# A change to a kernel

A Trainium2 kernel in raw Bass. Each change is traced through the code before it is run; then its result is given, and at the end why.

## The inputs

From the reference program:

~~~python
kernel_name = 'mk_dlrm_tower_d1_rec_r8_937e51'
~~~

The reference program's inputs, by name, type and shape:

~~~text
r_dense_features: float32 [512, 128]
ids: int32 [512, 26]
tbl_0: float32 [1250, 128]
tbl_1: float32 [1000, 128]
tbl_2: float32 [1250, 128]
tbl_3: float32 [125000, 128]
tbl_4: float32 [12500, 128]
tbl_5: float32 [1250, 128]
tbl_6: float32 [1000, 128]
tbl_7: float32 [1000, 128]
tbl_8: float32 [12500, 128]
tbl_9: float32 [12500, 128]
tbl_10: float32 [1000, 128]
tbl_11: float32 [1250, 128]
tbl_12: float32 [12500, 128]
tbl_13: float32 [1000, 128]
tbl_14: float32 [12500, 128]
tbl_15: float32 [1000, 128]
tbl_16: float32 [1000, 128]
tbl_17: float32 [1250, 128]
tbl_18: float32 [12500, 128]
tbl_19: float32 [12500, 128]
tbl_20: float32 [1250, 128]
tbl_21: float32 [1000, 128]
tbl_22: float32 [1000, 128]
tbl_23: float32 [12500, 128]
tbl_24: float32 [1000, 128]
tbl_25: float32 [1000, 128]
W_top1: float32 [607, 512]
b_top1: float32 [512]
W_top2: float32 [512, 256]
b_top2: float32 [256]
W_top3: float32 [256, 1]
~~~

## The kernel

This version passes the check below.

~~~python
from contextlib import ExitStack
import numpy as np
import concourse.bass as bass
from concourse import mybir
ALU = mybir.AluOpType
ACT = mybir.ActivationFunctionType
F32 = mybir.dt.float32
F32R = mybir.dt.float32r
I32 = mybir.dt.int32
U32 = mybir.dt.uint32
P = 128
BATCH, DIM, TABLES = 512, 128, 26
TILES = BATCH // P
FEATURES = TABLES + 1
H1, H2 = 512, 256
ROWS = [1250, 1000, 1250, 125000, 12500, 1250, 1000, 1000, 12500, 12500, 1000, 1250, 12500,
        1000, 12500, 1000, 1000, 1250, 12500, 12500, 1250, 1000, 1000, 12500, 1000, 1000]
ONEHOT = [1, 6, 7, 10, 13, 15, 16, 21]
GATHERED = [t for t in range(TABLES) if t not in ONEHOT]
NOH, NG = len(ONEHOT), len(GATHERED)
CHUNKS = 8
OH_P = ROWS[ONEHOT[0]] // CHUNKS
PARTS = 2
SLOT_FEATURE = [0] + [1 + t for t in ONEHOT] + [1 + t for t in GATHERED]
SLOTS = 32
REACH = FEATURES // 2
VECTORS = REACH + 1
QUADS = P // 4
UNITS = [(0, 12, 0), (12, 8, 1), (20, 12, 0)]
REGION_BANKS = [3, 2]
BLOCKS = 4
CLASSES = -(-VECTORS // BLOCKS)
SCALAR_MOVES = (2, 3)
GROUP = 4
GROUPS = [list(range(g, min(g + GROUP, NG))) for g in range(0, NG, GROUP)]
LANDED_BEFORE_NEXT = (1, 3)
RING = 3
WARM_UP = 24
HALVES = 2
def class_vectors(k):
    return min(BLOCKS, VECTORS - BLOCKS * k)
def block_partitions(r):
    return 32 * sum(class_vectors(k) > r for k in range(CLASSES))
def plan_steps():
    groups = [("group", t, g) for t in range(TILES) for g in range(len(GROUPS))]
    steps = [("offset", 0), ("prep", 0, 0), ("prep", 0, 1), ("offset", 1), ("prep", 1, 0), ("prep", 1, 1)]
    for i in range(NOH):
        ahead = [("offset", i + 2), ("prep", i + 2, 0), ("prep", i + 2, 1)] if i + 2 < NOH else []
        steps += ahead[0:2] + [("onehot", i)] + ahead[2:3]
        if i == 0:
            steps.append(("dense",))
        elif i <= 6:
            steps.append(groups.pop(0))
    def take(t, n):
        out = [x for x in groups[:n] if x[1] <= t]
        del groups[:len(out)]
        return out
    def layers(t):
        return [("layer1", t, 0), ("layer1", t, 1), ("layer2", t)]
    for t in range(TILES):
        mine = take(t, len(GROUPS))
        before = layers(t - 1) if t else []
        steps += mine + before[0:1] + [("gram", t, 0), ("gram", t, 1)] + (before[1:2] or take(t + 1, 1))
        steps += [("gram", t, 2)] + take(t + 1, 1) + (before[2:3] or take(t + 1, 2)) + take(t + 1, 1)
    return steps + layers(TILES - 1)
STEPS = plan_steps()
def plan_ring():
    number, emptied_by = {}, {}
    for s in STEPS:
        if s[0] not in ("offset", "prep", "gram"):
            number[s] = len(number)
            emptied_by[s] = "scalar"
            if s[0] == "layer2" or (s[0] == "layer1" and s[2] == 1) or (s[0] == "group" and s[1] and s[2] % 2):
                emptied_by[s] = "vector"
    return number, emptied_by
USE, EMPTIED_BY = plan_ring()
USES = sorted(USE, key=USE.get)
def emptied(engine, last_use):
    return sum(EMPTIED_BY[s] == engine for s in USES[:last_use + 1])
def build(nc, dense, ids_cols, ids_rows, tables, w_pairs, w_dense_a, w_dense_b, b1, w2, b2, w3, out):
    ctx = ExitStack()
    with ctx:
        def sb(name, shape, dt=F32):
            return ctx.enter_context(nc.sbuf_tensor(name, shape, dt))
        def sem(name):
            return ctx.enter_context(nc.semaphore(name))
        idx = sb("idx", [P, TILES * TABLES], I32)
        ids_bc = sb("ids_bc", [P, 4, BATCH], I32)
        row = sb("row", [P, 1])
        minus_row = sb("minus_row", [P, 1])
        ident = sb("ident", [P, P])
        dense_sb = sb("dense_sb", [P, TILES, DIM])
        gath = sb("gath", [P, 2, NG, DIM])
        xT = sb("xT", [P, TILES, QUADS, 4, SLOTS])
        table = sb("table", [P, 3, CHUNKS * DIM])
        parts = sb("parts", [P, 2, PARTS, CHUNKS * DIM], F32R)
        offset = sb("offset", [P, 3, BATCH])
        onehot = sb("onehot", [P, 2, CHUNKS, BATCH], F32R)
        overlaid = sb("overlaid", [P, REACH], I32)
        stage = sb("stage", [P, 2, 4, VECTORS, QUADS])
        pairs = sb("pairs", [P, 2, BLOCKS, P])
        wp = sb("wp", [P, BLOCKS, H1])
        wd = sb("wd", [P, 3, H1])
        denseT = sb("denseT", [P, BATCH])
        b1_sb = sb("b1_sb", [P, H1 // P])
        w2_sb = sb("w2_sb", [P, H1 // P, H2])
        b2_bc = sb("b2_bc", [P, H2])
        w3_bc = sb("w3_bc", [P, H2])
        h1T = sb("h1T", [P, 2, H1 // P, P])
        h2 = sb("h2", [P, H2])
        h2w = sb("h2w", [P, H2])
        y = sb("y", [P, TILES])
        bank = [ctx.enter_context(nc.psum_tensor(f"bank{i}", [P, 512], F32)) for i in range(RING)]
        gram = [ctx.enter_context(nc.psum_tensor(f"gram{i}", [P, 4 * banks, P], F32))
                for i, banks in enumerate(REGION_BANKS)]
        idx_loaded = sem("idx_loaded")
        ids_loaded = [sem(f"ids_loaded{i}") for i in range(NOH)]
        table_loaded = [sem(f"table_loaded{i}") for i in range(NOH)]
        dense_loaded = sem("dense_loaded")
        wd_loaded = sem("wd_loaded")
        wp_loaded = sem("wp_loaded")
        b1_loaded = sem("b1_loaded")
        w2_loaded = sem("w2_loaded")
        b2_loaded = sem("b2_loaded")
        w3_loaded = sem("w3_loaded")
        rows_in = [[sem(f"rows_in{p}_{g}") for g in range(len(GROUPS))] for p in range(2)]
        ident_zeroed = sem("ident_zeroed")
        ident_ready = sem("ident_ready")
        row_ready = sem("row_ready")
        minus_row_ready = sem("minus_row_ready")
        pads_zeroed = sem("pads_zeroed")
        wd_summed = sem("wd_summed")
        offset_ready = sem("offset_ready")
        onehots_ready = sem("onehots_ready")
        high_ready = sem("high_ready")
        parts_ready = sem("parts_ready")
        half_used = sem("half_used")
        bank_full = sem("bank_full")
        freed = {"scalar": sem("freed_by_scalar"), "vector": sem("freed_by_vector")}
        gram_full = sem("gram_full")
        base_copied = sem("base_copied")
        mask_filled = sem("mask_filled")
        mask_ready = sem("mask_ready")
        staged = sem("staged")
        moved = {"scalar": sem("moved_by_scalar"), "vector": sem("moved_by_vector")}
        denseT_copied = sem("denseT_copied")
        h2_biased = sem("h2_biased")
        y_ready = sem("y_ready")
        y_stored = sem("y_stored")
        block = ctx.enter_context(nc.Block())
        @block.sync
        def _(sp):
            sp.dma_start(idx[:], ids_cols).then_inc(idx_loaded, 16)
            def load_ids(i):
                if i >= 4:
                    sp.wait_ge(offset_ready, i - 3)
                sp.dma_start(ids_bc[0:OH_P, i % 4, :], ids_rows[i:i + 1, :].broadcast_to([OH_P, BATCH])
                             ).then_inc(ids_loaded[i], 16)
            def load_table(i):
                if i >= 3:
                    sp.wait_ge(parts_ready, HALVES * (i - 2))
                sp.dma_start(table[0:OH_P, i % 3, :],
                             tables[ONEHOT[i]].rearrange("(p c) d -> p (c d)", c=CHUNKS)
                             ).then_inc(table_loaded[i], 16)
            load_table(0)
            load_table(1)
            load_ids(1)
            load_table(2)
            load_ids(2)
            sp.dma_start(dense_sb[:], dense).then_inc(dense_loaded, 16)
            sp.dma_start(wd[:, 0, :], w_dense_a).then_inc(wd_loaded, 16)
            sp.dma_start(wd[:, 1, :], w_dense_b).then_inc(wd_loaded, 16)
            full = sum(block_partitions(r) == P for r in range(BLOCKS))
            last = block_partitions(BLOCKS - 1)
            sp.dma_start(wp[:, 0:full, :], w_pairs[:, 0:full, :]).then_inc(wp_loaded, 16)
            sp.dma_start(wp[0:last, full:BLOCKS, :], w_pairs[0:last, full:BLOCKS, :]).then_inc(wp_loaded, 16)
            for i in range(3, NOH):
                load_ids(i)
                load_table(i)
            sp.dma_start(b1_sb[:], b1).then_inc(b1_loaded, 16)
            sp.dma_start(w2_sb[:], w2).then_inc(w2_loaded, 16)
            sp.dma_start(b2_bc[:], b2.broadcast_to([P, H2])).then_inc(b2_loaded, 16)
            sp.dma_start(w3_bc[:], w3.broadcast_to([P, H2])).then_inc(w3_loaded, 16)
            for t in range(TILES):
                sp.wait_ge(y_ready, t + 1)
                sp.dma_start(out[t * P:(t + 1) * P, :], y[:, t:t + 1]).then_inc(y_stored, 16)
            sp.wait_ge(y_stored, 16 * TILES)
        @block.gpsimd
        def _(pool):
            nc.gpsimd.iota(row[:], [[0, 1]], base=0, channel_multiplier=CHUNKS,
                           allow_small_or_imprecise_dtypes=True).then_inc(row_ready, 1)
            nc.gpsimd.memset(ident[:], 0.0).then_inc(ident_zeroed, 1)
            pool.wait_ge(ident_zeroed, 1)
            nc.gpsimd.affine_select(out=ident[:], in_=ident[:], compare_op=ALU.not_equal, fill=1.0, base=0,
                                    pattern=[[-1, P]], channel_multiplier=1).then_inc(ident_ready, 1)
            for j in range(4):
                mask = overlaid[32 * j:32 * j + 32, :]
                nc.gpsimd.memset(mask, 1).then_inc(mask_filled, 1)
                pool.wait_ge(mask_filled, 3 * j + 1)
                nc.gpsimd.affine_select(out=mask, in_=mask, compare_op=ALU.is_gt, fill=0.0, base=0,
                                        pattern=[[-1, REACH]], channel_multiplier=1).then_inc(mask_filled, 1)
                pool.wait_ge(mask_filled, 3 * j + 2)
                nc.gpsimd.affine_select(out=mask, in_=mask, compare_op=ALU.is_ge, fill=0.0, base=REACH,
                                        pattern=[[1, REACH]], channel_multiplier=-1).then_inc(mask_filled, 1)
                pool.wait_ge(mask_filled, 3 * j + 3)
                pool.sem_inc(mask_ready, 1)
            pool.wait_ge(idx_loaded, 16)
            for t in range(TILES):
                for g, group in enumerate(GROUPS):
                    if t >= 2:
                        pool.wait_ge(bank_full, USE[("group", t - 2, g)] + 1)
                    for s in group:
                        nc.gpsimd.indirect_dma_start(
                            gath[:, t % 2, s, :], None, tables[GATHERED[s]],
                            bass.IndirectOffsetOnAxis(
                                idx[:, t * TABLES + GATHERED[s]:t * TABLES + GATHERED[s] + 1].bitcast(U32), 0),
                        ).then_inc(rows_in[t % 2][g], 16)
                    if g in LANDED_BEFORE_NEXT:
                        pool.wait_ge(rows_in[t % 2][g], 16 * len(group) * (t // 2 + 1))
        def unit_columns(s, first, n):
            _, t, u = s
            first_quad, quads, region = UNITS[u]
            return (stage[:, t % 2, :, 0:n, first_quad:first_quad + quads],
                    gram[region][:, 0:quads, 0:4 * FEATURES].rearrange("p q (j c) -> p j c q", j=4)[:, :, first:first + n, :])
        def moves(t, classes):
            for k in classes:
                for j in range(4):
                    n = class_vectors(k)
                    yield (pairs[32 * k:32 * k + 32, t % 2, 0:n, QUADS * j:QUADS * j + QUADS],
                           stage[32 * j:32 * j + 32, t % 2, j, BLOCKS * k:BLOCKS * k + n, :])
        def feature_bank(s):
            src = bank[USE[s] % RING]
            if s[0] == "dense":
                return (xT[:, :, :, :, 0].rearrange("p t q j -> p t j q"),
                        src[:].rearrange("p (t j q) -> p t j q", t=TILES, j=4))
            if s[0] == "onehot":
                return (xT[:, :, :, :, 1 + s[1]].rearrange("p t q j -> p t j q"),
                        src[:].rearrange("p (t j q) -> p t j q", t=TILES, j=4))
            _, t, g = s
            s0, n = 1 + NOH + GROUPS[g][0], len(GROUPS[g])
            return (xT[:, t, :, :, s0:s0 + n].rearrange("p q j s -> p s j q"),
                    src[:, 0:n * P].rearrange("p (s j q) -> p s j q", s=n, j=4))
        def hidden(s):
            _, t, half = s
            for n in range(H1 // P // HALVES):
                c = half * (H1 // P // HALVES) + n
                yield h1T[:, t % 2, c, :], bank[USE[s] % RING][:, n * P:(n + 1) * P], b1_sb[:, c:c + 1]
        @block.scalar
        def _(act):
            act.dma_start(ids_bc[0:OH_P, 0, :], ids_rows[0:1, :].broadcast_to([OH_P, BATCH])
                          ).then_inc(ids_loaded[0], 16)
            act.wait_ge(row_ready, 1)
            nc.scalar.activation(minus_row[:], row[:], ACT.Identity, scale=-1.0).then_inc(minus_row_ready, 1)
            act.wait_ge(minus_row_ready, 1)
            for s in STEPS:
                if s in USE and EMPTIED_BY[s] == "scalar":
                    act.wait_ge(bank_full, USE[s] + 1)
                if s[0] == "offset":
                    i = s[1]
                    act.wait_ge(ids_loaded[i], 16)
                    if i >= 3:
                        act.wait_ge(onehots_ready, HALVES * (i - 2))
                    nc.scalar.activation(offset[0:OH_P, i % 3, :], ids_bc[0:OH_P, i % 4, :], ACT.Identity,
                                         bias=minus_row[0:OH_P, :]).then_inc(offset_ready, 1)
                elif s[0] == "prep":
                    _, i, half = s
                    act.wait_ge(table_loaded[i], 16)
                    if i >= 2:
                        if half == 0:
                            act.wait_ge(half_used, i - 1)
                        else:
                            act.wait_ge(bank_full, USE[("onehot", i - 2)] + 1)
                    c = slice(half * CHUNKS * DIM // HALVES, (half + 1) * CHUNKS * DIM // HALVES)
                    nc.scalar.copy(parts[0:OH_P, i % 2, 0, c], table[0:OH_P, i % 3, c]).then_inc(high_ready, 1)
                elif s[0] == "gram":
                    n = len(UNITS) * s[1] + s[2]
                    act.wait_ge(gram_full, n + 1)
                    t, u = s[1:]
                    if t >= 2 and u == 0:
                        act.wait_ge(moved["vector"], t - 1)
                    dst, src = unit_columns(s, REACH, VECTORS)
                    nc.scalar.copy(dst, src).then_inc(base_copied, 1)
                    if u == len(UNITS) - 1:
                        if t >= 2:
                            act.wait_ge(bank_full, USE[("layer1", t - 2, 1)] + 1)
                        act.wait_ge(staged, n + 1)
                        for dst, src in moves(t, SCALAR_MOVES):
                            last = nc.scalar.copy(dst, src)
                        last.then_inc(moved["scalar"], 1)
                elif s[0] == "layer1" and EMPTIED_BY[s] == "scalar":
                    if s == ("layer1", 0, 0):
                        act.wait_ge(b1_loaded, 16)
                    if s[1] >= 2:
                        act.wait_ge(bank_full, USE[("layer2", s[1] - 2)] + 1)
                    for dst, src, bias in hidden(s):
                        last = nc.scalar.activation(dst, src, ACT.Relu, bias=bias)
                    last.then_inc(freed["scalar"], 1)
                elif s in USE and EMPTIED_BY[s] == "scalar":
                    if s[0] == "dense":
                        nc.scalar.copy(denseT[:], bank[USE[s] % RING][:]).then_inc(denseT_copied, 1)
                    dst, src = feature_bank(s)
                    nc.scalar.copy(dst, src).then_inc(freed["scalar"], 1)
        @block.vector
        def _(dve):
            nc.vector.memset(xT[:, :, :, :, FEATURES:SLOTS], 0.0).then_inc(pads_zeroed, 1)
            for s in STEPS:
                if s in USE and EMPTIED_BY[s] == "vector":
                    dve.wait_ge(bank_full, USE[s] + 1)
                if s[0] == "prep":
                    _, i, half = s
                    b = i % 2
                    if half == 0:
                        dve.wait_ge(offset_ready, i + 1)
                    if i >= 2:
                        if half == 0:
                            dve.wait_ge(half_used, i - 1)
                        else:
                            dve.wait_ge(bank_full, USE[("onehot", i - 2)] + 1)
                    for c in range(half * CHUNKS // HALVES, (half + 1) * CHUNKS // HALVES):
                        last = nc.vector.tensor_scalar(onehot[0:OH_P, b, c, :], offset[0:OH_P, i % 3, :], float(c),
                                                       None, ALU.is_equal)
                    last.then_inc(onehots_ready, 1)
                    dve.wait_ge(high_ready, HALVES * i + half + 1)
                    c = slice(half * CHUNKS * DIM // HALVES, (half + 1) * CHUNKS * DIM // HALVES)
                    nc.vector.tensor_tensor(parts[0:OH_P, b, 1, c], table[0:OH_P, i % 3, c],
                                            parts[0:OH_P, b, 0, c].bitcast(F32), ALU.subtract
                                            ).then_inc(parts_ready, 1)
                elif s[0] == "gram":
                    n = len(UNITS) * s[1] + s[2]
                    if n == 0:
                        dve.wait_ge(mask_ready, 4)
                    t, u = s[1:]
                    dve.wait_ge(base_copied, n + 1)
                    dst, src = unit_columns(s, 0, REACH)
                    mask = overlaid[:].unsqueeze(1).unsqueeze(3).broadcast_to([P, 4, REACH, UNITS[u][1]])
                    nc.vector.copy_predicated(dst, mask, src).then_inc(staged, 1)
                    if u == len(UNITS) - 1:
                        if t >= 2:
                            dve.wait_ge(bank_full, USE[("layer1", t - 2, 1)] + 1)
                        dve.wait_ge(staged, n + 1)
                        for dst, src in moves(t, [k for k in range(CLASSES) if k not in SCALAR_MOVES]):
                            last = nc.vector.tensor_copy(dst, src)
                        last.then_inc(moved["vector"], 1)
                elif s[0] == "layer1" and EMPTIED_BY[s] == "vector":
                    if s == ("layer1", 0, 1):
                        dve.wait_ge(b1_loaded, 16)
                    if s[1] >= 2:
                        dve.wait_ge(bank_full, USE[("layer2", s[1] - 2)] + 1)
                    for dst, src, bias in hidden(s):
                        last = nc.vector.tensor_scalar(dst, src, bias, 0.0, ALU.add, ALU.max)
                    last.then_inc(freed["vector"], 1)
                elif s[0] == "layer2":
                    t = s[1]
                    if t == 0:
                        dve.wait_ge(b2_loaded, 16)
                        dve.wait_ge(w3_loaded, 16)
                    else:
                        dve.wait_ge(y_ready, t)
                    nc.vector.tensor_tensor(h2[:], bank[USE[s] % RING][:, 0:H2], b2_bc[:], ALU.add
                                            ).then_inc(freed["vector"], 1)
                    dve.wait_ge(freed["vector"], emptied("vector", USE[s]))
                    nc.vector.scalar_tensor_tensor(out=h2w[:], in0=h2[:], scalar=0.0, in1=w3_bc[:], op0=ALU.max,
                                                   op1=ALU.mult, accum_out=y[:, t:t + 1]).then_inc(y_ready, 1)
                elif s in USE and EMPTIED_BY[s] == "vector":
                    dst, src = feature_bank(s)
                    nc.vector.tensor_copy(dst, src).then_inc(freed["vector"], 1)
                if s == ("dense",):
                    dve.wait_ge(wd_loaded, 32)
                    nc.vector.tensor_tensor(wd[:, 2, :], wd[:, 0, :], wd[:, 1, :], ALU.add).then_inc(wd_summed, 1)
        @block.tensor
        def _(pe):
            def wait_emptied(last_use):
                for engine in freed:
                    if emptied(engine, last_use):
                        pe.wait_ge(freed[engine], emptied(engine, last_use))
            pe.wait_ge(ident_ready, 1)
            for _ in range(WARM_UP):
                nc.tensor.transpose(bank[0][:, 0:P], ident[:], ident[:])
            for s in STEPS:
                if s in USE:
                    dst = bank[USE[s] % RING]
                    if USE[s] >= RING:
                        wait_emptied(USE[s] - RING)
                if s[0] == "dense":
                    pe.wait_ge(dense_loaded, 16)
                    for t in range(TILES):
                        last = nc.tensor.transpose(dst[:, t * P:(t + 1) * P], dense_sb[:, t, :], ident[:])
                    last.then_inc(bank_full, 1)
                elif s[0] == "onehot":
                    i = s[1]
                    for c in range(CHUNKS):
                        if c % (CHUNKS // HALVES) == 0:
                            half = HALVES * i + c // (CHUNKS // HALVES)
                            pe.wait_ge(onehots_ready, half + 1)
                            pe.wait_ge(parts_ready, half + 1)
                        for part in range(PARTS):
                            last = nc.tensor.matmul(dst[:], parts[0:OH_P, i % 2, part, c * DIM:(c + 1) * DIM],
                                                    onehot[0:OH_P, i % 2, c, :],
                                                    start=(c == 0 and part == 0),
                                                    stop=(c == CHUNKS - 1 and part == PARTS - 1))
                        if c == CHUNKS // HALVES - 1:
                            last.then_inc(half_used, 1)
                    last.then_inc(bank_full, 1)
                elif s[0] == "group":
                    _, t, g = s
                    pe.wait_ge(rows_in[t % 2][g], 16 * len(GROUPS[g]) * (t // 2 + 1))
                    for n, slot in enumerate(GROUPS[g]):
                        last = nc.tensor.transpose(dst[:, n * P:(n + 1) * P], gath[:, t % 2, slot, :], ident[:])
                    last.then_inc(bank_full, 1)
                elif s[0] == "gram":
                    _, t, u = s
                    n = len(UNITS) * t + u
                    if n == 0:
                        pe.wait_ge(pads_zeroed, 1)
                    if u == 0:
                        wait_emptied(max(USE[x] for x in USE if x[0] in ("dense", "onehot") or
                                         (x[0] == "group" and x[1] == t)))
                    first_quad, quads, region = UNITS[u]
                    earlier = [m for m in range(n) if UNITS[m % len(UNITS)][2] == region]
                    if earlier:
                        pe.wait_ge(staged, earlier[-1] + 1)
                    for q in range(quads):
                        quad = xT[:, t, first_quad + q, :, :]
                        last = nc.tensor.matmul(gram[region][:, q, 0:4 * FEATURES], quad, quad[:, :, 0:FEATURES],
                                                start=True, stop=True)
                    last.then_inc(gram_full, 1)
                elif s[0] == "layer1":
                    _, t, half = s
                    if t == 0:
                        pe.wait_ge(wd_summed, 1)
                        pe.wait_ge(denseT_copied, 1)
                        pe.wait_ge(wp_loaded, 32)
                    for engine in moved:
                        pe.wait_ge(moved[engine], t + 1)
                    for n in range(H1 // P // HALVES):
                        h = slice((half * (H1 // P // HALVES) + n) * P, (half * (H1 // P // HALVES) + n + 1) * P)
                        to = dst[:, n * P:(n + 1) * P]
                        nc.tensor.matmul(to, wd[:, 2, h], denseT[:, t * P:(t + 1) * P], start=True, stop=False)
                        for r in range(BLOCKS):
                            k = block_partitions(r)
                            last = nc.tensor.matmul(to, wp[0:k, r, h], pairs[0:k, t % 2, r, :],
                                                    start=False, stop=(r == BLOCKS - 1))
                    last.then_inc(bank_full, 1)
                elif s[0] == "layer2":
                    t = s[1]
                    if t == 0:
                        pe.wait_ge(w2_loaded, 16)
                    for c in range(H1 // P):
                        if c % (H1 // P // HALVES) == 0:
                            half = ("layer1", t, c // (H1 // P // HALVES))
                            pe.wait_ge(freed[EMPTIED_BY[half]], emptied(EMPTIED_BY[half], USE[half]))
                        last = nc.tensor.matmul(dst[:, 0:H2], h1T[:, t % 2, c, :], w2_sb[:, c, :],
                                                start=(c == 0), stop=(c == H1 // P - 1))
                    last.then_inc(bank_full, 1)
def pair_rows():
    first = np.cumsum([0] + [FEATURES - 1 - f for f in range(FEATURES - 1)])
    rows = np.full((P, BLOCKS), -1)
    for m in range(VECTORS):
        for slot in range(FEATURES):
            column = m if m < slot <= m + REACH and m < REACH else m + REACH
            if (slot - column) % FEATURES in range(1, REACH + 1):
                lo, hi = sorted((SLOT_FEATURE[slot], SLOT_FEATURE[column]))
                rows[32 * (m // BLOCKS) + slot, m % BLOCKS] = DIM + first[lo] + hi - lo - 1
    assert sorted(rows[rows >= 0]) == list(range(DIM, DIM + FEATURES * REACH))
    return rows
def kernel(**inputs):
    import concourse.bacc as bacc
    from concourse.bass_utils import run_bass_kernel_spmd
    w1 = np.asarray(inputs["W_top1"])
    ids = np.asarray(inputs["ids"])
    rows = pair_rows()
    w_pairs = np.zeros((P, BLOCKS, H1), w1.dtype)
    w_pairs[rows >= 0] = w1[rows[rows >= 0]]
    arrays = {
        "dense": np.asarray(inputs["r_dense_features"]).reshape(TILES, P, DIM).transpose(1, 0, 2),
        "ids_cols": ids.reshape(TILES, P, TABLES).transpose(1, 0, 2).reshape(P, TILES * TABLES),
        "ids_rows": ids.T[ONEHOT],
        **{f"tbl_{t}": np.asarray(inputs[f"tbl_{t}"]) for t in range(TABLES)},
        "w_pairs": w_pairs,
        "w_dense_a": w1[:DIM],
        "w_dense_b": w1[-DIM:],
        "b1": np.asarray(inputs["b_top1"]).reshape(H1 // P, P).T,
        "w2": np.asarray(inputs["W_top2"]).reshape(H1 // P, P, H2).transpose(1, 0, 2),
        "b2": np.asarray(inputs["b_top2"]).reshape(1, H2),
        "w3": np.asarray(inputs["W_top3"]).reshape(1, H2),
    }
    arrays = {f"in_{k}": np.ascontiguousarray(v) for k, v in arrays.items()}
    nc = bacc.Bacc("TRN2", target_bir_lowering=False, num_devices=1)
    aps = {k[3:]: nc.dram_tensor(k, v.shape, mybir.dt.from_np(v.dtype), kind="ExternalInput").ap()
           for k, v in arrays.items()}
    out = nc.dram_tensor("out", (BATCH, 1), F32, kind="ExternalOutput").ap()
    build(nc, aps["dense"], aps["ids_cols"], aps["ids_rows"], [aps[f"tbl_{t}"] for t in range(TABLES)],
          aps["w_pairs"], aps["w_dense_a"], aps["w_dense_b"], aps["b1"], aps["w2"], aps["b2"], aps["w3"], out)
    return run_bass_kernel_spmd(nc, [arrays], core_ids=[0]).results[0]["out"]
~~~

## The check

Each version is built for the chip and then run in the instruction-level simulator with its race detector on. The run must end, and the outputs must be finite and agree with the reference within bounds. A version can fail by a data race, a semaphore race, a deadlock, NaN or inf, wrong values, a read of memory that it has not written, or a refusal by the build. The simulator fills memory that was never written with NaN and refuses most reads of bytes that still belong to an earlier tile.

## Change 1, to the kernel above

~~~diff
--- before.py
+++ after.py
@@ -15,26 +15,27 @@
 H1, H2 = 512, 256
 ROWS = [1250, 1000, 1250, 125000, 12500, 1250, 1000, 1000, 12500, 12500, 1000, 1250, 12500,
         1000, 12500, 1000, 1000, 1250, 12500, 12500, 1250, 1000, 1000, 12500, 1000, 1000]
-ONEHOT = [1, 6, 7, 10, 13, 15, 16, 21]
+ONEHOT = [1, 6, 7, 10, 13, 15, 16, 21, 22, 24, 25]
 GATHERED = [t for t in range(TABLES) if t not in ONEHOT]
 NOH, NG = len(ONEHOT), len(GATHERED)
 CHUNKS = 8
-OH_P = ROWS[ONEHOT[0]] // CHUNKS
+PADDED_ROWS = P * CHUNKS
 PARTS = 2
 SLOT_FEATURE = [0] + [1 + t for t in ONEHOT] + [1 + t for t in GATHERED]
 SLOTS = 32
 REACH = FEATURES // 2
 VECTORS = REACH + 1
 QUADS = P // 4
-UNITS = [(0, 12, 0), (12, 8, 1), (20, 12, 0)]
-REGION_BANKS = [3, 2]
+UNITS = [(0, 8, 0), (8, 8, 1), (16, 8, 0), (24, 8, 1)]
+REGION_BANKS = [2, 2]
 BLOCKS = 4
 CLASSES = -(-VECTORS // BLOCKS)
 SCALAR_MOVES = (2, 3)
 GROUP = 4
 GROUPS = [list(range(g, min(g + GROUP, NG))) for g in range(0, NG, GROUP)]
-LANDED_BEFORE_NEXT = (1, 3)
-RING = 3
+RING = 4
+GROUP_BEHIND = {1: 1, 3: 1, 4: 1, 6: 1, 7: 1, 9: 1, 10: 1}
+LANDED_BEFORE_NEXT = (0, 1, 2, 3)
 WARM_UP = 24
 HALVES = 2
 def class_vectors(k):
@@ -43,34 +44,39 @@
     return 32 * sum(class_vectors(k) > r for k in range(CLASSES))
 def plan_steps():
     groups = [("group", t, g) for t in range(TILES) for g in range(len(GROUPS))]
-    steps = [("offset", 0), ("prep", 0, 0), ("prep", 0, 1), ("offset", 1), ("prep", 1, 0), ("prep", 1, 1)]
-    for i in range(NOH):
-        ahead = [("offset", i + 2), ("prep", i + 2, 0), ("prep", i + 2, 1)] if i + 2 < NOH else []
-        steps += ahead[0:2] + [("onehot", i)] + ahead[2:3]
-        if i == 0:
-            steps.append(("dense",))
-        elif i <= 6:
-            steps.append(groups.pop(0))
     def take(t, n):
         out = [x for x in groups[:n] if x[1] <= t]
         del groups[:len(out)]
         return out
+    def ahead(i):
+        if i >= NOH:
+            return [], []
+        return [("bcast", i), ("offset", i), ("prep", i, 0)], [("prep", i, 1)]
+    steps = []
+    for i in range(2):
+        steps += ahead(i)[0] + ahead(i)[1]
+    for i in range(NOH):
+        first, second = ahead(i + 2)
+        steps += first + [("onehot", i)] + second
+        if i == 0:
+            steps.append(("dense",))
+        steps += take(TILES, GROUP_BEHIND.get(i, 0))
     def layers(t):
         return [("layer1", t, 0), ("layer1", t, 1), ("layer2", t)]
     for t in range(TILES):
-        mine = take(t, len(GROUPS))
+        steps += take(t, len(GROUPS))
         before = layers(t - 1) if t else []
-        steps += mine + before[0:1] + [("gram", t, 0), ("gram", t, 1)] + (before[1:2] or take(t + 1, 1))
-        steps += [("gram", t, 2)] + take(t + 1, 1) + (before[2:3] or take(t + 1, 2)) + take(t + 1, 1)
+        steps += [("gram", t, 0), ("gram", t, 1)] + take(t + 1, 1 if t == 0 else 0) + before[0:2]
+        steps += [("gram", t, 2), ("gram", t, 3)] + before[2:3]
     return steps + layers(TILES - 1)
 STEPS = plan_steps()
 def plan_ring():
     number, emptied_by = {}, {}
     for s in STEPS:
-        if s[0] not in ("offset", "prep", "gram"):
+        if s[0] not in ("bcast", "offset", "prep", "gram"):
             number[s] = len(number)
             emptied_by[s] = "scalar"
-            if s[0] == "layer2" or (s[0] == "layer1" and s[2] == 1) or (s[0] == "group" and s[1] and s[2] % 2):
+            if s[0] == "layer2" or (s[0] == "layer1" and s[2] == 1) or (s[0] == "group" and s[1] > 1 and s[2] % 2):
                 emptied_by[s] = "vector"
     return number, emptied_by
 USE, EMPTIED_BY = plan_ring()
@@ -85,8 +91,9 @@
         def sem(name):
             return ctx.enter_context(nc.semaphore(name))
         idx = sb("idx", [P, TILES * TABLES], I32)
-        ids_bc = sb("ids_bc", [P, 4, BATCH], I32)
-        row = sb("row", [P, 1])
+        ids_in = sb("ids_in", [NOH, BATCH], I32)
+        ids_r = sb("ids_r", [NOH, BATCH], F32R)
+        pick = sb("pick", [NOH, NOH], F32R)
         minus_row = sb("minus_row", [P, 1])
         ident = sb("ident", [P, P])
         dense_sb = sb("dense_sb", [P, TILES, DIM])
@@ -114,7 +121,10 @@
         gram = [ctx.enter_context(nc.psum_tensor(f"gram{i}", [P, 4 * banks, P], F32))
                 for i, banks in enumerate(REGION_BANKS)]
         idx_loaded = sem("idx_loaded")
-        ids_loaded = [sem(f"ids_loaded{i}") for i in range(NOH)]
+        ids_loaded = sem("ids_loaded")
+        ids_rounded = sem("ids_rounded")
+        pick_ready = sem("pick_ready")
+        bcast_full = sem("bcast_full")
         table_loaded = [sem(f"table_loaded{i}") for i in range(NOH)]
         dense_loaded = sem("dense_loaded")
         wd_loaded = sem("wd_loaded")
@@ -126,7 +136,6 @@
         rows_in = [[sem(f"rows_in{p}_{g}") for g in range(len(GROUPS))] for p in range(2)]
         ident_zeroed = sem("ident_zeroed")
         ident_ready = sem("ident_ready")
-        row_ready = sem("row_ready")
         minus_row_ready = sem("minus_row_ready")
         pads_zeroed = sem("pads_zeroed")
         wd_summed = sem("wd_summed")
@@ -151,32 +160,23 @@
         @block.sync
         def _(sp):
             sp.dma_start(idx[:], ids_cols).then_inc(idx_loaded, 16)
-            def load_ids(i):
-                if i >= 4:
-                    sp.wait_ge(offset_ready, i - 3)
-                sp.dma_start(ids_bc[0:OH_P, i % 4, :], ids_rows[i:i + 1, :].broadcast_to([OH_P, BATCH])
-                             ).then_inc(ids_loaded[i], 16)
             def load_table(i):
                 if i >= 3:
                     sp.wait_ge(parts_ready, HALVES * (i - 2))
-                sp.dma_start(table[0:OH_P, i % 3, :],
-                             tables[ONEHOT[i]].rearrange("(p c) d -> p (c d)", c=CHUNKS)
+                sp.dma_start(table[:, i % 3, :], tables[ONEHOT[i]].rearrange("(p c) d -> p (c d)", c=CHUNKS)
                              ).then_inc(table_loaded[i], 16)
             load_table(0)
             load_table(1)
-            load_ids(1)
+            sp.dma_start(dense_sb[:], dense).then_inc(dense_loaded, 16)
             load_table(2)
-            load_ids(2)
-            sp.dma_start(dense_sb[:], dense).then_inc(dense_loaded, 16)
             sp.dma_start(wd[:, 0, :], w_dense_a).then_inc(wd_loaded, 16)
             sp.dma_start(wd[:, 1, :], w_dense_b).then_inc(wd_loaded, 16)
+            for i in range(3, NOH):
+                load_table(i)
             full = sum(block_partitions(r) == P for r in range(BLOCKS))
             last = block_partitions(BLOCKS - 1)
             sp.dma_start(wp[:, 0:full, :], w_pairs[:, 0:full, :]).then_inc(wp_loaded, 16)
             sp.dma_start(wp[0:last, full:BLOCKS, :], w_pairs[0:last, full:BLOCKS, :]).then_inc(wp_loaded, 16)
-            for i in range(3, NOH):
-                load_ids(i)
-                load_table(i)
             sp.dma_start(b1_sb[:], b1).then_inc(b1_loaded, 16)
             sp.dma_start(w2_sb[:], w2).then_inc(w2_loaded, 16)
             sp.dma_start(b2_bc[:], b2.broadcast_to([P, H2])).then_inc(b2_loaded, 16)
@@ -187,23 +187,20 @@
             sp.wait_ge(y_stored, 16 * TILES)
         @block.gpsimd
         def _(pool):
-            nc.gpsimd.iota(row[:], [[0, 1]], base=0, channel_multiplier=CHUNKS,
-                           allow_small_or_imprecise_dtypes=True).then_inc(row_ready, 1)
             nc.gpsimd.memset(ident[:], 0.0).then_inc(ident_zeroed, 1)
             pool.wait_ge(ident_zeroed, 1)
             nc.gpsimd.affine_select(out=ident[:], in_=ident[:], compare_op=ALU.not_equal, fill=1.0, base=0,
                                     pattern=[[-1, P]], channel_multiplier=1).then_inc(ident_ready, 1)
-            for j in range(4):
-                mask = overlaid[32 * j:32 * j + 32, :]
-                nc.gpsimd.memset(mask, 1).then_inc(mask_filled, 1)
-                pool.wait_ge(mask_filled, 3 * j + 1)
-                nc.gpsimd.affine_select(out=mask, in_=mask, compare_op=ALU.is_gt, fill=0.0, base=0,
-                                        pattern=[[-1, REACH]], channel_multiplier=1).then_inc(mask_filled, 1)
-                pool.wait_ge(mask_filled, 3 * j + 2)
-                nc.gpsimd.affine_select(out=mask, in_=mask, compare_op=ALU.is_ge, fill=0.0, base=REACH,
-                                        pattern=[[1, REACH]], channel_multiplier=-1).then_inc(mask_filled, 1)
-                pool.wait_ge(mask_filled, 3 * j + 3)
-                pool.sem_inc(mask_ready, 1)
+            nc.gpsimd.iota(minus_row[:], [[0, 1]], base=0, channel_multiplier=-CHUNKS,
+                           allow_small_or_imprecise_dtypes=True).then_inc(minus_row_ready, 1)
+            mask = overlaid[0:32, :]
+            nc.gpsimd.memset(mask, 1).then_inc(mask_filled, 1)
+            pool.wait_ge(mask_filled, 1)
+            nc.gpsimd.affine_select(out=mask, in_=mask, compare_op=ALU.is_gt, fill=0.0, base=0,
+                                    pattern=[[-1, REACH]], channel_multiplier=1).then_inc(mask_filled, 1)
+            pool.wait_ge(mask_filled, 2)
+            nc.gpsimd.affine_select(out=mask, in_=mask, compare_op=ALU.is_ge, fill=0.0, base=REACH,
+                                    pattern=[[1, REACH]], channel_multiplier=-1).then_inc(mask_filled, 1)
             pool.wait_ge(idx_loaded, 16)
             for t in range(TILES):
                 for g, group in enumerate(GROUPS):
@@ -222,6 +219,8 @@
             first_quad, quads, region = UNITS[u]
             return (stage[:, t % 2, :, 0:n, first_quad:first_quad + quads],
                     gram[region][:, 0:quads, 0:4 * FEATURES].rearrange("p q (j c) -> p j c q", j=4)[:, :, first:first + n, :])
+        def bcast_bank(i):
+            return gram[i % 2][:, 0:BATCH // P, :].rearrange("p a b -> p (a b)")
         def moves(t, classes):
             for k in classes:
                 for j in range(4):
@@ -247,21 +246,22 @@
                 yield h1T[:, t % 2, c, :], bank[USE[s] % RING][:, n * P:(n + 1) * P], b1_sb[:, c:c + 1]
         @block.scalar
         def _(act):
-            act.dma_start(ids_bc[0:OH_P, 0, :], ids_rows[0:1, :].broadcast_to([OH_P, BATCH])
-                          ).then_inc(ids_loaded[0], 16)
-            act.wait_ge(row_ready, 1)
-            nc.scalar.activation(minus_row[:], row[:], ACT.Identity, scale=-1.0).then_inc(minus_row_ready, 1)
+            act.dma_start(ids_in[:], ids_rows).then_inc(ids_loaded, 16)
+            act.wait_ge(ident_ready, 1)
+            nc.scalar.copy(pick[:], ident[0:NOH, 0:NOH]).then_inc(pick_ready, 1)
+            act.wait_ge(ids_loaded, 16)
+            nc.scalar.copy(ids_r[:], ids_in[:]).then_inc(ids_rounded, 1)
             act.wait_ge(minus_row_ready, 1)
             for s in STEPS:
                 if s in USE and EMPTIED_BY[s] == "scalar":
                     act.wait_ge(bank_full, USE[s] + 1)
                 if s[0] == "offset":
                     i = s[1]
-                    act.wait_ge(ids_loaded[i], 16)
+                    act.wait_ge(bcast_full, i + 1)
                     if i >= 3:
                         act.wait_ge(onehots_ready, HALVES * (i - 2))
-                    nc.scalar.activation(offset[0:OH_P, i % 3, :], ids_bc[0:OH_P, i % 4, :], ACT.Identity,
-                                         bias=minus_row[0:OH_P, :]).then_inc(offset_ready, 1)
+                    nc.scalar.activation(offset[:, i % 3, :], bcast_bank(i), ACT.Identity,
+                                         bias=minus_row[:]).then_inc(offset_ready, 1)
                 elif s[0] == "prep":
                     _, i, half = s
                     act.wait_ge(table_loaded[i], 16)
@@ -271,7 +271,7 @@
                         else:
                             act.wait_ge(bank_full, USE[("onehot", i - 2)] + 1)
                     c = slice(half * CHUNKS * DIM // HALVES, (half + 1) * CHUNKS * DIM // HALVES)
-                    nc.scalar.copy(parts[0:OH_P, i % 2, 0, c], table[0:OH_P, i % 3, c]).then_inc(high_ready, 1)
+                    nc.scalar.copy(parts[:, i % 2, 0, c], table[:, i % 3, c]).then_inc(high_ready, 1)
                 elif s[0] == "gram":
                     n = len(UNITS) * s[1] + s[2]
                     act.wait_ge(gram_full, n + 1)
@@ -303,6 +303,9 @@
         @block.vector
         def _(dve):
             nc.vector.memset(xT[:, :, :, :, FEATURES:SLOTS], 0.0).then_inc(pads_zeroed, 1)
+            dve.wait_ge(mask_filled, 3)
+            for j in range(1, 4):
+                nc.vector.tensor_copy(overlaid[32 * j:32 * j + 32, :], overlaid[0:32, :]).then_inc(mask_ready, 1)
             for s in STEPS:
                 if s in USE and EMPTIED_BY[s] == "vector":
                     dve.wait_ge(bank_full, USE[s] + 1)
@@ -317,18 +320,18 @@
                         else:
                             dve.wait_ge(bank_full, USE[("onehot", i - 2)] + 1)
                     for c in range(half * CHUNKS // HALVES, (half + 1) * CHUNKS // HALVES):
-                        last = nc.vector.tensor_scalar(onehot[0:OH_P, b, c, :], offset[0:OH_P, i % 3, :], float(c),
+                        last = nc.vector.tensor_scalar(onehot[:, b, c, :], offset[:, i % 3, :], float(c),
                                                        None, ALU.is_equal)
                     last.then_inc(onehots_ready, 1)
                     dve.wait_ge(high_ready, HALVES * i + half + 1)
                     c = slice(half * CHUNKS * DIM // HALVES, (half + 1) * CHUNKS * DIM // HALVES)
-                    nc.vector.tensor_tensor(parts[0:OH_P, b, 1, c], table[0:OH_P, i % 3, c],
-                                            parts[0:OH_P, b, 0, c].bitcast(F32), ALU.subtract
+                    nc.vector.tensor_tensor(parts[:, b, 1, c], table[:, i % 3, c],
+                                            parts[:, b, 0, c].bitcast(F32), ALU.subtract
                                             ).then_inc(parts_ready, 1)
                 elif s[0] == "gram":
                     n = len(UNITS) * s[1] + s[2]
                     if n == 0:
-                        dve.wait_ge(mask_ready, 4)
+                        dve.wait_ge(mask_ready, 3)
                     t, u = s[1:]
                     dve.wait_ge(base_copied, n + 1)
                     dst, src = unit_columns(s, 0, REACH)
@@ -381,6 +384,15 @@
                     dst = bank[USE[s] % RING]
                     if USE[s] >= RING:
                         wait_emptied(USE[s] - RING)
+                if s[0] == "bcast":
+                    i = s[1]
+                    if i == 0:
+                        pe.wait_ge(pick_ready, 1)
+                        pe.wait_ge(ids_rounded, 1)
+                    if i >= 2:
+                        pe.wait_ge(offset_ready, i - 1)
+                    nc.tensor.matmul(bcast_bank(i), pick[:, i:i + 1].broadcast_to([NOH, P]), ids_r[:],
+                                     start=True, stop=True).then_inc(bcast_full, 1)
                 if s[0] == "dense":
                     pe.wait_ge(dense_loaded, 16)
                     for t in range(TILES):
@@ -394,8 +406,8 @@
                             pe.wait_ge(onehots_ready, half + 1)
                             pe.wait_ge(parts_ready, half + 1)
                         for part in range(PARTS):
-                            last = nc.tensor.matmul(dst[:], parts[0:OH_P, i % 2, part, c * DIM:(c + 1) * DIM],
-                                                    onehot[0:OH_P, i % 2, c, :],
+                            last = nc.tensor.matmul(dst[:], parts[:, i % 2, part, c * DIM:(c + 1) * DIM],
+                                                    onehot[:, i % 2, c, :],
                                                     start=(c == 0 and part == 0),
                                                     stop=(c == CHUNKS - 1 and part == PARTS - 1))
                         if c == CHUNKS // HALVES - 1:
@@ -412,6 +424,7 @@
                     n = len(UNITS) * t + u
                     if n == 0:
                         pe.wait_ge(pads_zeroed, 1)
+                        pe.wait_ge(offset_ready, NOH)
                     if u == 0:
                         wait_emptied(max(USE[x] for x in USE if x[0] in ("dense", "onehot") or
                                          (x[0] == "group" and x[1] == t)))
@@ -475,7 +488,8 @@
         "dense": np.asarray(inputs["r_dense_features"]).reshape(TILES, P, DIM).transpose(1, 0, 2),
         "ids_cols": ids.reshape(TILES, P, TABLES).transpose(1, 0, 2).reshape(P, TILES * TABLES),
         "ids_rows": ids.T[ONEHOT],
-        **{f"tbl_{t}": np.asarray(inputs[f"tbl_{t}"]) for t in range(TABLES)},
+        **{f"tbl_{t}": np.asarray(inputs[f"tbl_{t}"]) for t in GATHERED},
+        **{f"tbl_{t}": np.pad(np.asarray(inputs[f"tbl_{t}"]), ((0, PADDED_ROWS - ROWS[t]), (0, 0))) for t in ONEHOT},
         "w_pairs": w_pairs,
         "w_dense_a": w1[:DIM],
         "w_dense_b": w1[-DIM:],
~~~

### Trace

1. The hunks in order.
- Constants: ONEHOT 8 to 11 tables, `PADDED_ROWS` 1024, UNITS four of 8 quads, REGION_BANKS [2, 2], RING 4, GROUP_BEHIND, LANDED_BEFORE_NEXT.
- Plan: new step `bcast`, new group placement, layers between grams 1 and 2, vector emptying only for t > 1.
- Buffers: `ids_bc` and `row` go; `ids_in`, `ids_r`, `pick` come; semaphores `ids_rounded`, `pick_ready`, `bcast_full` are added, and `ids_loaded` becomes one semaphore.
- Sync queue: id loads go, tables load 128 partitions, `wp` comes after the tables.
- Pool: iota writes `minus_row`, and only mask rows 0:32 are built.
- `bcast_bank`: first bank of gram[i % 2].
- Scalar: pick, ids rounding, offset from PSUM. Vector: mask copies, full partitions. PE: bcast matmul, wait `offset_ready` NOH.
- Host: padding of one-hot tables.

2. Constants. ROWS at 1, 6, 7, 10, 13, 15, 16, 21, 22, 24, 25 are all 1000, so each pad is 24 rows, giving 1024 = 128 * 8. NG = 15; GROUPS have 4, 4, 4, 3. Slots: one-hots 1..11, then s0 = 12 + {0, 4, 8, 12}, ending at 26. That fills 27 features exactly. `pair_rows` reads SLOT_FEATURE, which follows the new order.

3. Space. SBUF loses `ids_bc` (8192 bytes) and 3072 bytes of `gath`, and gains 2048 + 2048 + 44, so it shrinks. PSUM: 4 ring banks + 2 + 2 = 8, exactly the eight the Trainium skill's page on PSUM gives. Eight quads of 128 fp32 are 4096 bytes, two banks, and each quad output of 108 columns stays in one bank.

4. Plan by hand. Start: bcast 0, offset 0, prep 0 both halves, the same for 1. Loop i=0: bcast 2, offset 2, prep(2,0), onehot 0, prep(2,1), dense. GROUP_BEHIND sums to 7, so groups (0,0..3) and (1,0..2) go in the loop. For t=0, `take(0, 4)` sees (1,3) first and takes none; after gram(0,1), `take(1, 1)` takes (1,3). For t=1 none; t=2 and t=3 take four each. All 16 are placed, each before its tile's gram. `bcast` is excluded from USE, so no ring slot is charged to it.

5. Can bcast deadlock? PE bcast(i) waits `offset_ready` i-1, that is offset(i-2). bcast(2) needs offset(0), which needs `bcast_full` 1 and no later PE step. Middle: bcast(6), placed before onehot(4), needs offset(4); Scalar reaches it after onehot(1) is emptied and needs onehots_ready 4 from prep(1,1). Both lie earlier in STEPS. prep(i+2,0) waits `half_used` i+1 from onehot(i), later in STEPS, but PE's bcast(i+2) before it waits only offset(i), which Scalar has ahead of prep(i+2,0). No cycle forms.

6. PSUM of bcast: is gram[i % 2] overwritten while Scalar reads it? bcast(2) writes gram[0] after offset(0) is complete. bcast(3) writes gram[1] after offset(1). Gram n=0 waits `offset_ready` 11, so offset(10) has left gram[0] and offset(9) gram[1]; n=1 follows on the same queue. The first bank holds [P, 512], the allowed output size for one matmul.

7. Operands of bcast. lhsT is [11, 128] with step 0, rhs [11, 512], both F32R and both written by Scalar copies into F32R tiles. `pick` column i has 1 at partition i, so each output row is ids row i. Ids are at most 999, ten bits, times 1.0; values survive rounding unless float32r keeps fewer. The Trainium skill does not say how a zero column step behaves for float32r; its fast-load range -1023 to 1024 does include 0. PE waits `pick_ready` and `ids_rounded`; Scalar waits `ident_ready` and `ids_loaded` 16 before them. Every byte is written first.

8. Offset values. `minus_row` = -8p from iota, waited by Scalar before the loop. id - 8p equals c exactly for row 8p + c. Partitions 125..127 hold zeros and match no id; both parts of zero are zero. Offset slot i % 3 is rewritten after onehots_ready 2(i-2), prep(i-3) complete.

9. Sync queue. load_table(3) waits parts_ready 2, prep(0) done; load_table(10) waits 16, prep(7) done, the former holder of slot 1. parts_ready follows high_ready, so Scalar's reads are over too. `dense` and `wd` are issued before the first such wait, so PE's dense step and Vector's `wd_loaded` 32 do not depend on later tables. `wp`, b1, w2 follow load_table(10) and are needed only in layer1.

10. Mask. Pool increments mask_filled three times, with waits between. Vector waits 3, then copies rows 0:32 to three other blocks with one input each, incrementing mask_ready to 3, which the first gram awaits before `copy_predicated`. The old patterns used relative partitions, so copies are equal. The removed `sem_inc` left no waiter at 4.

11. Gram regions. n = 4t + u. n=2 has earlier [0], waits staged 1; n=3 waits 2; n=4 waits 3; n=15 waits 14. Vector waits base_copied n+1 before its read, so staged closes both readers. UNITS cover quads 0..31. Moves wait staged n+1 at u=3 and, from t=2, bank_full of layer1(t-2,1), which sits in loop t-1. Stage reuse: Scalar at u=0 waits moved["vector"] t-1.

12. Layers between gram(t,1) and gram(t,2): layer1(t-1) waits both moved at t, raised at gram(t-1,3), earlier. layer2(t-1) follows gram(t,3), its h1T reads waited through `freed`. h1T[t % 2] is reused after bank_full of layer2(t-2), issued earlier.

13. Ring of 4. Use u waits all uses up to u-4 emptied on both engines. xT for gram t: `wait_emptied(max(...))` reaches group(1,3) for t=1, all emptied by Scalar up to there, and group(3,3) for t=3, on both engines.

14. Gathers. Pool for t=2 waits bank_full of group(0,g), so rows_in[0][g] is consumed at 64 (48 for the last) before rising to 128 (96). LANDED_BEFORE_NEXT waits the same full counts. No partial count serves as completion.

15. Weighing: no order is missing, no bytes go unwritten, no capacity is passed. The riskiest new access is bcast writing the gram banks; `pe.wait_ge(offset_ready, i - 1)` and `pe.wait_ge(offset_ready, NOH)` close it. Some doubt stays with the zero-step float32r stationary operand. The forecast is a pass.

Verdict before the run: it passes the check (chance of passing: 87 in 100).

### Result

The version passed the check. It also gave the right result on a Trainium2 chip.

## Why change 1 passed

A near version failed with a data race:

~~~text
RaceCondition: Serialization hazard (Pool instruction with Q7 core 2 reading SBUF partitions 32-47 then Pool instruction with Q7 core 0 reading SBUF partitions 32-47): the earlier instruction completes at semaphore $124 >= 64 and engine Pool has only waited for $124 >= 0 when the current instruction issues; two Q7 cores both reading, or both writing, the same 16 SBUF partitions at the same time can corrupt data and hang the Pool engine (seen on trn2 hardware). Make the Pool engine wait for the earlier instruction's completion before it issues the current one.
Earlier instruction:
[cut]
~~~

From that version to this one (the hunks that bear on the fault; one other is left out):

~~~diff
--- before.py
+++ after.py
@@ -194,15 +194,12 @@
             nc.gpsimd.iota(minus_row[:], [[0, 1]], base=0, channel_multiplier=-CHUNKS,
                            allow_small_or_imprecise_dtypes=True).then_inc(minus_row_ready, 1)
-            def build_mask(j):
-                mask = overlaid[32 * j:32 * j + 32, :]
-                nc.gpsimd.memset(mask, 1).then_inc(mask_filled, 1)
-                pool.wait_ge(mask_filled, 3 * j + 1)
-                nc.gpsimd.affine_select(out=mask, in_=mask, compare_op=ALU.is_gt, fill=0.0, base=0,
-                                        pattern=[[-1, REACH]], channel_multiplier=1).then_inc(mask_filled, 1)
-                pool.wait_ge(mask_filled, 3 * j + 2)
-                nc.gpsimd.affine_select(out=mask, in_=mask, compare_op=ALU.is_ge, fill=0.0, base=REACH,
-                                        pattern=[[1, REACH]], channel_multiplier=-1).then_inc(mask_filled, 1)
-                pool.wait_ge(mask_filled, 3 * j + 3)
-                pool.sem_inc(mask_ready, 1)
+            mask = overlaid[0:32, :]
+            nc.gpsimd.memset(mask, 1).then_inc(mask_filled, 1)
+            pool.wait_ge(mask_filled, 1)
+            nc.gpsimd.affine_select(out=mask, in_=mask, compare_op=ALU.is_gt, fill=0.0, base=0,
+                                    pattern=[[-1, REACH]], channel_multiplier=1).then_inc(mask_filled, 1)
+            pool.wait_ge(mask_filled, 2)
+            nc.gpsimd.affine_select(out=mask, in_=mask, compare_op=ALU.is_ge, fill=0.0, base=REACH,
+                                    pattern=[[1, REACH]], channel_multiplier=-1).then_inc(mask_filled, 1)
             pool.wait_ge(idx_loaded, 16)
             for t in range(TILES):
@@ -216,6 +213,4 @@
                                 idx[:, t * TABLES + GATHERED[s]:t * TABLES + GATHERED[s] + 1].bitcast(U32), 0),
                         ).then_inc(rows_in[t % 2][g], 16)
-                    if t == 0:
-                        build_mask(g)
                     if g in LANDED_BEFORE_NEXT:
                         pool.wait_ge(rows_in[t % 2][g], 16 * len(group) * (t // 2 + 1))
@@ -309,4 +304,7 @@
         def _(dve):
             nc.vector.memset(xT[:, :, :, :, FEATURES:SLOTS], 0.0).then_inc(pads_zeroed, 1)
+            dve.wait_ge(mask_filled, 3)
+            for j in range(1, 4):
+                nc.vector.tensor_copy(overlaid[32 * j:32 * j + 32, :], overlaid[0:32, :]).then_inc(mask_ready, 1)
             for s in STEPS:
                 if s in USE and EMPTIED_BY[s] == "vector":
~~~

The easiest break is on the Pool queue. Here all its mask work uses `mask = overlaid[0:32, :]` and precedes the gathers. The last `affine_select` has no Pool wait behind it, but mask and gathers both start at partition 0, so each 16-partition block keeps its own core. Vector waits `mask_filled` 3 and copies the rows to the other three blocks.

The near version called `build_mask(g)` between the gathers of group g and their wait on `rows_in`. At j = 1 the mask starts at partition 32, so core 0 serves partitions 32-47, while a gather whose index operand starts at 0 has core 2 there. The message's 64 is 16 * 4, one group's gathers, and its 0 says Pool had waited for none of them. The pair is likely a group 1 gather and the first `affine_select` of `build_mask(1)`; the message does not name them.

The deciding rule comes from the message, with cores counted from the operand's start partition: two cores must not both read, or both write, the same 16 partitions at once.

The starting kernel also built masks at 32, 64 and 96 on Pool, but before every gather and with `pool.wait_ge(mask_filled, 3 * j + 3)` after each.

The trace in hindsight. The forecast was right. Steps 5, 6 and 11 carry it for the reused gram banks, and step 14 for the gather counts. One detail is false: step 9 says w2 is needed only in layer1, but PE waits `w2_loaded` at the first layer2, which comes later still, so the step's conclusion stands. The trace also has a gap: step 10 follows the mask semaphores and the Vector copies, but never asks which Q7 cores serve the mask rows and the gathers' index column, so the hazard the near version shows stays unexamined. Step 15 ranks the bcast writes as riskiest. The result settles step 7's doubt about the zero-step float32r stationary operand, in the simulator and on the chip.

To carry over. When Pool compute on a partition slice moves next to gathers issued from Pool, count the Q7 cores from each operand's start partition, and look for a Pool wait on the earlier completion wherever two different cores meet on the same 16 partitions.
